# A change to a kernel

A Trainium2 kernel in raw Bass. Each change is traced through the code before it is run; then its result is given, and at the end why.

## The inputs

From the reference program:

~~~python
kernel_name = 'mk_conv_attn_hybrid_d4_conv_nhwc384_r4_58aba1'
~~~

The reference program's inputs, by name, type and shape:

~~~text
x: float32 [8, 16, 16, 96]
L0_conv_w1: float32 [16, 9, 8, 12, 12, 2]
L0_conv_b1: float32 [16, 9, 8, 12, 2]
L0_conv_norm1_w: float32 [96]
L0_conv_norm1_b: float32 [96]
L0_conv_norm2_w: float32 [96]
L0_conv_norm2_b: float32 [96]
L0_conv_mlp_w1: float32 [96, 384]
L0_conv_mlp_b1: float32 [384]
L0_conv_mlp_w2: float32 [384, 96]
L0_conv_mlp_b2: float32 [96]
L1_conv_n1_g: float32 [96]
L1_conv_n1_b: float32 [96]
L1_conv_w_in: float32 [96, 192]
L1_conv_b_in: float32 [192]
L1_conv_k_conv: float32 [3, 3, 1, 192]
L1_conv_on_g: float32 [192]
L1_conv_on_b: float32 [192]
L1_conv_w_out: float32 [192, 96]
L1_conv_b_out: float32 [96]
L1_conv_n2_g: float32 [96]
L1_conv_n2_b: float32 [96]
L1_conv_w1: float32 [96, 384]
L1_conv_b1: float32 [384]
L1_conv_w2: float32 [384, 96]
L1_conv_b2: float32 [96]
L2_attn_w_attn: float32 [96, 288]
L2_attn_w_proj: float32 [96, 96]
L2_ffn_W1: float32 [384, 96]
L2_ffn_b1: float32 [384]
L2_ffn_W2: float32 [96, 384]
L2_ffn_b2: float32 [96]
L3_attn_W_qkv: float32 [96, 288]
L3_attn_W_proj: float32 [96, 96]
L3_attn_b_proj: float32 [96]
L3_ffn_gate_w: float32 [96, 4]
L3_ffn_gate_b: float32 [4]
L3_ffn_w1: float32 [4, 96, 384]
L3_ffn_b1: float32 [4, 384]
L3_ffn_w2: float32 [4, 384, 96]
L3_ffn_b2: float32 [4, 96]
~~~

## The kernel

This version passes the check below. Parts that the changes do not touch are left out, as marked.

~~~python
from contextlib import ExitStack
import numpy as np
import concourse.bass as bass
from concourse import mybir
F32 = mybir.dt.float32
F32R = mybir.dt.float32r
I32 = mybir.dt.int32
BF16 = mybir.dt.bfloat16
ALU = mybir.AluOpType
ACT = mybir.ActivationFunctionType
AX = mybir.AxisListType
B, HH, WW, C = 8, 16, 16, 96
P = 128
TOK = HH * WW
HALVES = TOK // P
# ... lines 16 to 18 left out
CN = IMGS * TOK
# ... lines 20 to 26 left out
GR = GB * BS
# ... lines 28 to 36 left out
KT = 2
KP = len(KEPT) // KT
# ... lines 39 to 44 left out
IMG = PW * (HH + 1)
LEAD = PW + 1
TAPS = [(dy, dx) for dy in (-1, 0, 1) for dx in (-1, 0, 1)]
PE_TAPS = 4
NH, HD = 6, 16
# ... lines 50 to 55 stand in the diff
QG = 5
G1, G2 = HID // QG, C // QG
QB, QEPS = 128.0, 1e-5
QIMGS = QG * (B // QG)
NE = 4
LN_EPS = 1e-5
# ... lines 62 to 68 stand in the diff
        out[name] = (at, at + w)
        at += w
    return out, at
def chunks_of(l):
# ... lines 73 to 75 left out
CONV_DVE = [("update", L0B, 0), ("moments", L1A, 0), ("scale", L1A, 0), ("update", L0B, 1),
            ("moments", L1A, 1), ("scale", L1A, 1), ("update", L0B, 2), ("moments", L1A, 2),
            ("scale", L1A, 2), ("update", L0B, 3), ("moments", L1A, 3), ("scale", L1A, 3),
# ... lines 79 to 83 left out
            ("moments", L1M, 0), ("scale", L1M, 0), ("taps", "m3", 4), ("taps", "m3", 5),
            ("taps", "m3", 6), ("taps", "m3", 7), ("taps", "m3", 8), ("moments", L1M, 1),
            ("taps", "s1", 4), ("taps", "s1", 5), ("scale", L1M, 1), ("update", L1A, 0),
            ("taps", "s1", 6), ("taps", "s1", 7), ("taps", "s1", 8), ("moments", L1B, 0),
            ("update", L1A, 1), ("moments", L1B, 1), ("scale", L1B, 0), ("moments", L1M, 2),
            ("scale", L1B, 1), ("scale", L1M, 2), ("moments", L1M, 3), ("scale", L1M, 3),
            ("update", L1A, 2), ("moments", L1B, 2), ("update", L1A, 3), ("moments", L1B, 3),
            ("scale", L1B, 2), ("scale", L1B, 3), ("update", L1B, 0), ("moments", A2, 0),
            ("scale", A2, 0), ("update", L1B, 1), ("moments", A2, 1), ("scale", A2, 1),
            ("update", L1B, 2), ("moments", A2, 2), ("scale", A2, 2), ("update", L1B, 3),
            ("moments", A2, 3), ("scale", A2, 3)]
CONV_PE = [("turn", L0B, 1), ("up", 0, 0), ("turn", L0B, 2), ("up", 0, 1), ("down", 0, 0),
# ... lines 96 to 99 left out
           ("mix", 0), ("taps", "m3"), ("mix", 1), ("turn_m", 0), ("taps", "s1"), ("loc", "m3"),
           ("loc", "m2"), ("wout", 0), ("turn_m", 1), ("wout", 1), ("loc", "s1"), ("mix", 2),
           ("mix", 3), ("turn", L1B, 1), ("turn_m", 2), ("turn", L1B, 0), ("turn_m", 3),
# ... lines 103 to 106 left out
        ("turn", L1B, 2): 10, "scores": 10}
LN_SEQ = [(l, c) for l in (L0A, L0B) for c in range(CHUNKS)]
LN_SEQ += [x[1:] for x in CONV_DVE if x[0] == "moments"]
SLOTS = [(0, 0), (0, 3), (0, 1), (0, 2), (1, 3), (1, 0), (1, 1), (1, 2)]
# ... lines 111 to 117 stand in the diff
            ("clip", 0): (35, 36), "qgelu": 36, "qdown": 42, ("qmax", 1): (42, 42), ("gamma_max", 1): 45,
            ("gamma_spread", 1): 47, ("clip", 1): (47, 47), "norm2": 49, "scale2": 50, "turn2": 52},
         1: {"turn": 27, "qup": 28, ("qmax", 0): (30, 30), ("gamma_max", 0): 33, ("gamma_spread", 0): 34,
            ("clip", 0): (34, 35), "qgelu": 35, "qdown": 38, ("qmax", 1): (38, 38), ("gamma_max", 1): 39,
# ... lines 122 to 126 left out
def side_bank(what, x, s):
# ... lines 128 to 131 left out
    if what == "gamma_max" and s % QSTEPS == 1:
        return 2
    if what == "gamma_spread" and s % QSTEPS == 0:
        return 7
    return 7 if what in ("down", "turn", "gate_scores") else 6
def quad_at(s, r, lag):
    i = s // QSTEPS - lag
    return i if s % QSTEPS == r and 0 <= i < NQ else None
def stream():
    hooks = {}
    def at(step, *what):
        hooks.setdefault(step, []).append(what)
    at(O["own"], "turn", A2, CHUNKS - 1)
    for j, (a, c) in enumerate(SLOTS):
        base = NI * j
# ... lines 147 to 154 stand in the diff
        at(base + O["proj"], "proj", j)
        at(base + O["norm"], "norm", nxt, c)
        at(base + O["scale"], "scale", nxt, c)
        if nxt != F2:
            at(base + O["turn"], "turn", nxt, c)
        if nxt == MO:
            for what in ("gate_scores", "gate_share", "gate_rank", "gate_norm"):
                at(base + O[what], what, c)
        if nxt == F2:
            chain = CHAIN[c]
            at(base + chain["turn"], "turn", F2, c)
            for k in range(HT):
                at(base + chain["qup"], "qup", c, k)
            n_images = dict(chunks_of(F2))[c] // HALVES
            for n in range(2):
                if n:
                    at(base + chain["qgelu"], "qgelu", c)
                    at(base + chain["qdown"], "qdown", c)
                for im in range(n_images):
                    at(base + chain["qmax", n][im], "qmax", n, c, im)
                for what in ("gamma_max", "gamma_spread"):
                    at(base + chain[what, n], what, n, c)
                for im in range(n_images):
                    at(base + chain["clip", n][im], "clip", n, c, im)
            at(base + chain["norm2"], "norm", A3, c)
            at(base + chain["scale2"], "scale", A3, c)
            at(base + chain["turn2"], "turn", A3, c)
    for e in range(NE):
        at(O["split_w"] + e, "split_w", e)
    for i in range(NE * CHUNKS):
        if i % NE == 0:
            at(STEPS + O["eup"] + 2 * i + O["split_x"], "split_x", i // NE)
        at(STEPS + O["eup"] + 2 * i, "eup", i)
        at(STEPS + O["edown"] + 2 * i, "edown", i)
    return [(s, hooks.get(s, [])) for s in range(max(hooks) + 1)]
LN_SEQ += [h[1:] for _, hooks in stream() for h in hooks if h[0] == "norm"]
GAMMA_SEQ = [h[1:] for _, hooks in stream() for h in hooks if h[0] == "gamma_max"]
LN_NO = {k: n + 1 for n, k in enumerate(LN_SEQ)}
GROUP = {"s": (0, 1), "t": (2, 3, 4, 5)}
def plan_banks():
# ... lines 195 to 219 left out
    for w in CONV_PE:
# ... lines 221 to 226 left out
        elif w[0] == "mix":
            for ho in range(HALVES):
                use((6 if w[1] == 3 else 2) + ho, "mix", w[1], ho)
# ... lines 230 to 241 left out
    for what, k in QKV_BANK.items():
        use(k, what, 0)
    for s, hooks in stream():
        for h in range(2):
            i = quad_at(s, 2 * h, 0)
            if i is not None:
                use_group("s", i, h)
# ... lines 249 to 255 stand in the diff
        if i is not None:
            use_group("t", i)
        for what, *x in hooks:
            if what == "qkv":
                for part, k in QKV_BANK.items():
                    use(k, part, *x)
            if what in ("turn", "turn_o", "turn_n", "qup", "gamma_max", "gamma_spread", "qdown", "gate_scores"):
                use(side_bank(what, x, s), what, *x)
            if what == "proj":
# ... lines 265 to 280 left out
def hybrid_kernel(nc, a, out):
    uses = plan_banks()
    ctx = ExitStack()
    with ctx:
        def sb(name, shape, dt=F32):
            return ctx.enter_context(nc.sbuf_tensor(name, shape, dt))
        def sem(name):
            return ctx.enter_context(nc.semaphore(name))
# ... lines 289 to 291 left out
        at_b, wb = spots(CONST_B)
        const_a, const_b = sb("const_a", [P, wa]), sb("const_b", [P, wb])
        ca = lambda n: const_a[:, at_a[n][0]:at_a[n][1]]
        cb = lambda n: const_b[:, at_b[n][0]:at_b[n][1]]
        ident = ca("ident")
        nmask, krow = ca("nmask"), ca("krow")
        dft = ca("dft").rearrange("p (h n) -> p h n", h=HALVES)
        idft = cb("idft").rearrange("p (k t) -> p k t", k=KT)
        mix = cb("mix").rearrange("p (h t) -> p h t", h=HALVES)
        ident_b, mask_b = sb("ident_b", [P, P], BF16), sb("mask_b", [P, P], BF16)
# ... lines 302 to 307 stand in the diff
        mlp_w1 = [sb(f"mlp_w1_{m}", [P, HID]) for m in range(2)]
        mlp_b1 = [sb(f"mlp_b1_{m}", [P, HT]) for m in range(2)]
        mlp_w2 = [sb(f"mlp_w2_{m}", [P, HT, C]) for m in range(2)]
        bias_row = {l: sb(f"bias_row{l}", [P, C]) for l in (L0B, L1B, F2)}
# ... lines 312 to 330 left out
        normed_t = [sb(f"normed_t{i}", [P, B * TOK]) for i in range(2)]
# ... lines 332 to 334 left out
        arena = sb("arena", [P, 24192])
        class Arena:
            def __init__(self):
                self.at = 0
            def __call__(self, shape, rows=P):
                n = int(np.prod(shape))
                assert self.at + n <= 24192, self.at + n
                v = arena[0:rows, self.at:self.at + n]
# ... lines 343 to 363 left out
        q_t, k_t = ar([2, QT_W]), ar([2, QT_W])
        probs_t = ar([2, STRIPS, 384])
        o_raw = ar([2, QT_W])
# ... lines 367 to 373 left out
        ar.at = max(ar.at, conv_end)
# ... lines 375 to 377 left out
        ar.at = max(ar.at, spec_end)
# ... lines 379 to 387 left out
        top_bits = sb("top_bits", [P, CN], I32)
        bank_filled = [sem(f"bank{i}_filled") for i in range(8)]
        bank_drained = [sem(f"bank{i}_drained") for i in range(8)]
        group_filled = {g: sem(f"group_{g}_filled") for g in GROUP}
        group_drained = {g: sem(f"group_{g}_drained") for g in GROUP}
        x_loaded = [sem(f"x_loaded{c}") for c in range(CHUNKS)]
        const_a_loaded, const_b_loaded = sem("const_a_loaded"), sem("const_b_loaded")
        block_w_loaded = [sem(f"block_w{g}_loaded") for g in range(2)]
        n1_loaded = sem("n1_loaded")
        l0_loaded, l1_loaded, l2_loaded, l3_loaded = (sem(f"l{i}_loaded") for i in range(4))
        q_loaded, stored = sem("q_loaded"), sem("stored")
        stats_ready, moments_ready = sem("stats_ready"), sem("moments_ready")
        eps_added = sem("eps_added")
        rstd_ready, normed_ready = sem("rstd_ready"), sem("normed_ready")
        gap_zero, spec_folded = sem("gap_zero"), sem("spec_folded")
        spec_w_zero, spec_w_rows = sem("spec_w0_zero"), sem("spec_w0_rows")
        spec_w_negated = [sem(f"spec_w{g}_negated") for g in range(2)]
        gain_ready, dc_ready = sem("gain_ready"), sem("dc_ready")
        spec_x_dve = sem("spec_x_dve")
        x_plus_xs, bias_added = sem("x_plus_xs"), sem("bias_added")
        idle_ready = sem("idle_ready")
        ones_ready, bf_ready = sem("ones_ready"), sem("bf_ready")
        sign_summed, sign_centred, sign_ready = sem("sign_summed"), sem("sign_centred"), sem("sign_ready")
        diag_ready, pad_zero, conv_step = sem("diag_ready"), sem("pad_zero"), sem("conv_step")
        kcol_loaded, mixed_rows, o_rows = sem("kcol_loaded"), sem("mixed_rows"), sem("o_rows")
        v_zero, v_pad_ready = sem("v_zero"), sem("v_pad_ready")
        w_heads_zero, w_heads_ready = sem("w_heads_zero"), sem("w_heads_ready")
# ... lines 415 to 420 stand in the diff
        x_split, w_split = sem("x_split"), sem("w_split")
        gate_step, gate_exp_ready = sem("gate_step"), sem("gate_exp_ready")
        def pe_bank(pe, *key):
            k, n, after = uses[key]
# ... lines 425 to 436 left out
        def group_landed(eng, *key):
            g, n, _ = uses[key]
            eng.wait_ge(group_drained[g], n + 1)
        def read_bank(eng, *key):
            k, n, _ = uses[key]
            eng.wait_ge(bank_filled[k], n + 1)
            return bank[k], bank_drained[k]
        def wait_normed(eng, l, c):
            eng.wait_ge(normed_ready, LN_NO[l, c])
        def landed(eng, *key):
            k, n, _ = uses[key]
            eng.wait_ge(bank_drained[k], n + 1)
        tok = lambda t, n=P: slice(P * t, P * t + n)
# ... lines 450 to 473 left out
        def spec_copies(g, b):
            rows = slice(0, 64 + GR)
            return (spec_x[rows, g, :, :, b].rearrange("p q n -> p n q"), bank[b][rows, POS * g:POS * g + POS],
                    block_gain[rows, g, :])
        def spec_pair(g, n, b, images=IMGS):
            rows = slice(0, 64 + GR)
# ... lines 480 to 498 left out
        def _(sp):
# ... lines 500 to 543 left out
            sp.dma_start(e_b2[:, :, :].rearrange("p e c -> p (e c)"),
                         a["L3_ffn_b2"].rearrange("(o e) c -> o (e c)", o=1).broadcast_to([P, NE * C])).then_inc(l3_loaded, 16)
# ... lines 546 to 550 left out
        def _(pe):
# ... lines 552 to 557 left out
            def keep_warm(n, *key):
                ps, _ = pe_bank(pe, *key)
# ... lines 560 to 716 left out
            def qkv(what, j):
# ... lines 718 to 728 left out
                elif what == "qkb":
                    for k in range(2):
                        for im in range(IMGS):
                            mm = nc.tensor.matmul(ps[64 * im:64 * im + 64, TOK * k:TOK * k + TOK],
                                                  w_heads[:, a, k, 4:6, :].rearrange("p h d -> p (h d)"),
                                                  normed_t[l % 2][:, ctok(c, TOK * im + TOK)][:, TOK * im:],
# ... lines 735 to 740 left out
            for what in QKV_BANK:
                qkv(what, 0)
            for s, hooks in stream():
                for h in range(2):
                    i = quad_at(s, 2 * h, 0)
                    if i is None:
                        continue
                    j, col0, heads = quad_of(i)
                    if s == 0:
                        warm = pe_group(pe, "s", 0, 0)[0]
                        for _ in range(WARM["scores"]):
# ... lines 752 to 756 left out
                    banks = pe_group(pe, "s", i, h)
                    for q0, n in ((0, P), (P, TOK)):
                        for e in range(2):
                            rows = slice(64 * h + 32 * e, 64 * h + 32 * e + 32)
                            nc.tensor.matmul(banks[e][:, q0:q0 + n], q_t[rows, j % 2, col0 + q0:col0 + q0 + P],
                                             k_t[rows, j % 2, col0:col0 + n], start=not q0, stop=False)
                    for e in range(2):
                        nc.tensor.matmul(banks[e][:, tok(0)], ident_b[:, :], mask_b[:, :], start=False, stop=False)
                        mm = nc.tensor.matmul(banks[e][:, tok(2)], ident_b[:, :], mask_b[:, :], start=False, stop=True)
                    mm.then_inc(group_filled["s"], 1)
                i = quad_at(s, 1, 1)
                if i is not None:
                    group_landed(pe, "s", i, 1)
                    ps, filled = pe_bank(pe, "nmax_t", i)
# ... lines 771 to 782 stand in the diff
                            mm = nc.tensor.matmul(ps[32 * r:32 * r + 32, P * k:TOK],
                                                  v_sb[:, CT * SLOTS[j][1] + HALVES * im + k, h, :],
                                                  probs_t[:, i % 2, r, TOK * k:TOK + P * k], start=(k == 0), stop=(k == 1))
                    mm.then_inc(filled, 1)
                i = quad_at(s, 3, 1)
                if i is not None:
                    j, col0, heads = quad_of(i)
                    landed(pe, "nmax_t", i)
                    banks = pe_group(pe, "t", i)
# ... lines 792 to 803 stand in the diff
                        for part in QKV_BANK:
                            qkv(part, *x)
                    if what == "turn_o":
                        j, g = x
                        for n in ((2,) if g else (0, 1)):
                            landed(pe, "o", QUADS * j + n)
                        ps, filled = pe_bank(pe, what, j, g)
                        for t in range(2 if g else CT):
                            half, im = divmod(t, IMGS)
                            at = CT + t if g else HALVES * im + half
                            mm = nc.tensor.transpose(ps[:, tok(t)], o_raw[:, j % 2, tok(at)], ident)
                        mm.then_inc(filled, 1)
                    if what == "turn_n":
                        j, = x
                        for g in range(2):
                            landed(pe, "turn_o", j, g)
                        ps, filled = pe_bank(pe, what, j)
                        for t in range(CT):
                            im, half = divmod(t, HALVES)
                            mm = nc.tensor.transpose(ps[0:C, tok(t)], o_norm[:, j % 2, IMGS * half + im, :], ident)
                        mm.then_inc(filled, 1)
                    if what == "proj":
                        j, = x
                        landed(pe, "turn_n", j)
                        pe.wait_ge(o_rows, 2)
                        ps, filled = pe_bank(pe, "down", j)
                        for t in range(CT):
                            mm = nc.tensor.matmul(ps[:, C * t:C * t + C], o_t[:, j % 2, tok(t)],
# ... lines 832 to 853 left out
                    if what == "gamma_spread":
                        k, _ = gamma_no(*x)
# ... lines 856 to 901 left out
        def _(act):
            def turned(l, c, width=CT):
                ps, drained = read_bank(act, "turn", l, c)
                dst = normed_t[l % 2][0:C, ctok(c, P * width)]
                if l in affine:
                    g, b = affine[l]
                    nc.scalar.activation(dst, ps[0:C, 0:P * width], ACT.Identity, bias=b[:, :],
                                         scale=g[:, :]).then_inc(drained, 1)
                else:
                    nc.scalar.activation(dst, ps[0:C, 0:P * width], ACT.Copy).then_inc(drained, 1)
# ... lines 912 to 914 left out
            for v in pad:
                nc.scalar.activation(v, idle_w[:, 0:1].broadcast_to([P, v.shape[-1]]), ACT.Copy).then_inc(pad_zero, 1)
            act.wait_ge(const_a_loaded, 16)
            act.wait_ge(gain_ready, 2)
            for b in SPEC_ACT:
# ... lines 920 to 925 left out
                for im in range(IMGS):
                    _, drained = read_bank(act, "dft", b + im)
                    dst, src, gain = spec_pair(1, GB - 1, b + im, 1)
                    nc.scalar.activation(dst, src, ACT.Identity, scale=gain).then_inc(drained, 1)
            act.wait_ge(block_w_loaded[0], 16)
            dst, src = spec_w_copy(0)
            nc.scalar.activation(dst, src, ACT.Copy, scale=-1.0).then_inc(spec_w_negated[0], 1)
            def spec_back(k):
                ps, drained = read_bank(act, "spec_t", k, 0)
                nc.scalar.activation(spec_ot[:, k, 0:OH, :].rearrange("p o m -> p (o m)"),
                                     ps[0:KROWS, 0:64 * OH], ACT.Copy).then_inc(drained, 1)
            for n in range(0, SBANKS, 2):
                if n == SBANKS - 1:
                    spec_back(0)
                ps, drained = read_bank(act, "spec", n)
# ... lines 941 to 947 left out
            for j, h in ((0, 0), (1, 0), (1, 1), (2, 0), (2, 1)):
                ps, drained = read_bank(act, "inv", 2 * j + h)
                nc.scalar.activation(inv_out(h, j), inv_bank(ps, j), ACT.Copy).then_inc(drained, 1)
            act.wait_ge(l0_loaded, 16 * L0_DMAS)
            turned(L0B, 0)
            for what, *args in CONV_PE:
                x = args[0] if args else None
                if what == "up":
                    m, c = args
                    for k in range(HT):
                        ps, drained = read_bank(act, "up", m, c, k)
# ... lines 959 to 964 left out
                elif what == "win":
# ... lines 966 to 968 left out
                    ps, drained = read_bank(act, "win", x, 0)
# ... lines 970 to 974 left out
                    ps, drained = read_bank(act, "win", x, 1)
# ... lines 976 to 979 left out
                elif what == "loc":
                    ps, drained = read_bank(act, "loc", x)
                    n = int(x[1])
                    for im in range(IMGS):
                        if x[0] == "m":
                            src = ps[:, tok(HALVES * im, HALVES * P)].rearrange("p (h c) -> p h c", h=HALVES)
                            last = nc.scalar.activation(loc[:, :, IMGS * n + im, 0:P], src, ACT.Copy)
                        else:
                            src = ps[:, tok(HALVES * im, HALVES * P)].rearrange("p (h k c) -> p h k c",
                                                                               h=HALVES, k=2)
                            b = 2 * IMGS * n + im
                            last = nc.scalar.activation(loc[:, :, b:b + IMGS + 1:IMGS, P:INNER], src, ACT.Copy)
                    last.then_inc(drained, 1)
                elif what == "turn_m":
                    for k in range(2):
                        ps, drained = read_bank(act, "turn_m", x, k)
                        nc.scalar.activation(mixed_t[k][0:C, ctok(x)], ps[0:C, :], ACT.Identity,
                                             bias=on_b[:, k:k + 1], scale=on_g[:, k:k + 1]).then_inc(drained, 1)
            def qkv(j):
                a, c = SLOTS[j]
                ps, drained = read_bank(act, "qa", j)
                nc.scalar.activation(q_t[:, j % 2, 0:CN], ps[:, :], ACT.Copy).then_inc(drained, 1)
                ps, drained = read_bank(act, "ka", j)
                nc.scalar.activation(k_t[:, j % 2, 0:CN], ps[:, :], ACT.Identity, bias=krow).then_inc(drained, 1)
                ps, drained = read_bank(act, "qkb", j)
                nc.scalar.activation(q_t[:, j % 2, CN:QT_W], ps[:, 0:TOK], ACT.Copy)
                nc.scalar.activation(k_t[:, j % 2, CN:QT_W], ps[:, TOK:CN], ACT.Identity, bias=krow).then_inc(drained, 1)
                ps, drained = read_bank(act, "v", j)
                if j == 0:
                    act.wait_ge(v_pad_ready, 1)
                nc.scalar.activation(v_sb[:, CT * c:CT * c + CT].rearrange("p t h d -> p (t h) d")[:, :, 0:HD],
# ... lines 1011 to 1016 stand in the diff
                    nc.scalar.activation(probs_t[:, i % 2], psum[:, 2:2 + STRIPS, 0:384], ACT.Exp
                                         ).then_inc(group_drained["t"], 1)
# ... lines 1019 to 1029 stand in the diff
                        nc.scalar.activation(o_t[0:C, j % 2, :], ps[0:C, :], ACT.Copy).then_inc(drained, 1)
                    if what == "turn":
                        l, c = x
                        turned(l, c, dict(chunks_of(l))[c])
                    if what == "qup":
                        c, k = x
                        n = TOK * len(images(c))
                        ps, drained = read_bank(act, what, c, k)
                        nc.scalar.activation(qy1[:, k, 0:n], ps[:, 0:n], ACT.Identity,
                                             bias=qb1[:, k:k + 1]).then_inc(drained, 1)
                    if what == "qgelu":
                        for im, b in enumerate(images(*x)):
                            act.wait_ge(qclip, b + 1)
                            nc.scalar.activation(qh[:, :, tok(HALVES * im, TOK)], qy1[:, :, tok(HALVES * im, TOK)],
                                                 ACT.Gelu, scale=qscale[:, 0, 0, b:b + 1]).then_inc(qh_ready, 1)
# ... lines 1045 to 1049 left out
                    if what == "eup":
                        i, = x
                        for k in range(HT):
                            ps, drained = read_bank(act, what, i, k)
# ... lines 1054 to 1056 left out
        def _(dve):
# ... lines 1058 to 1081 left out
            def norm(l, c, src):
# ... lines 1083 to 1088 left out
            def update(l, c):
                ps, drained = read_bank(dve, "down", l, c)
# ... lines 1091 to 1106 left out
            def mean_signs():
                ps, drained = read_bank(dve, "sign_means")
                nc.vector.tensor_scalar(qmean[:, 0, :], ps[:, 0:QG], 1.0 / (G1 * C), None, ALU.mult)
                nc.vector.tensor_scalar(qmean[:, 1, :], ps[:, QG:2 * QG], 1.0 / (G2 * HID), None,
                                        ALU.mult).then_inc(drained, 1)
# ... lines 1112 to 1122 left out
            for c in range(CHUNKS):
# ... lines 1124 to 1127 left out
                if c == 1:
# ... lines 1129 to 1131 left out
                    nc.vector.tensor_tensor(block_gain[:, :, :], nmask.unsqueeze(1).broadcast_to(every),
                                            n1[:, 0].unsqueeze(2).broadcast_to(every), ALU.mult).then_inc(gain_ready, 1)
# ... lines 1134 to 1138 left out
            for b in SPEC_DVE:
                ps, drained = read_bank(dve, "dft", b)
# ... lines 1141 to 1150 left out
            nc.vector.tensor_scalar(v, v, -1.0, None, ALU.mult).then_inc(spec_w_negated[1], 1)
# ... lines 1152 to 1156 left out
            def spec_back(k):
                ps, drained = read_bank(dve, "spec_t", k, 1)
                nc.vector.tensor_copy(spec_ot[:, k, OH:BS, :].rearrange("p o m -> p (o m)"),
                                      ps[0:KROWS, 0:64 * OH]).then_inc(drained, 1)
            for n in range(1, SBANKS, 2):
                ps, drained = read_bank(dve, "spec", n)
# ... lines 1163 to 1170 left out
            ps, drained = read_bank(dve, "inv", 1)
# ... lines 1172 to 1180 left out
            def conv_tap(u, n):
                k, first = int(u[0] == "s"), IMGS * int(u[1])
                dy, dx = TAPS[n]
                for im in range(IMGS):
                    dst = conv[k][:, first + im, :].rearrange("p (y x) -> p y x", x=WW)
                    src = window(k, first + im, dy, dx)
                    if n == PE_TAPS:
                        ps, drained = read_bank(dve, "taps", u, im)
                        nc.vector.scalar_tensor_tensor(dst, src, kcol[k][:, n:n + 1],
                                                       ps[:, 0:TOK].rearrange("p (y x) -> p y x", x=WW),
                                                       ALU.mult, ALU.add).then_inc(drained, 1)
# ... lines 1192 to 1196 left out
                    nc.vector.scalar_tensor_tensor(dst, src, kcol[k][:, n:n + 1], dst,
                                                   ALU.mult, ALU.add).then_inc(conv_step, 1)
            def mixed_tile(c):
                banks = [bank[uses["mix", c, ho][0]] for ho in range(HALVES)]
                return lambda t: banks[t % HALVES][:, INNER * (t // HALVES):INNER * (t // HALVES) + INNER]
            for what, *x in CONV_DVE:
# ... lines 1203 to 1214 left out
                if what == "scale":
                    l, c = x
                    scaled(l, c, mixed_tile(c) if l == L1M else x_tile(c))
                    if l == L1M:
                        dve.wait_ge(normed_ready, LN_NO[L1M, c])
                        for ho in range(HALVES):
                            dve.sem_inc(bank_drained[uses["mix", c, ho][0]], 1)
# ... lines 1222 to 1227 left out
            def split(hi, lo, v, done, n):
# ... lines 1229 to 1235 left out
                nc.vector.tensor_scalar(top, v.bitcast(I32), -4096, None, ALU.bitwise_and).then_inc(done, 1)
# ... lines 1237 to 1239 left out
            def gate_scores(c):
                sc, g1 = score[:, CT * c:CT * c + CT, :], gate1[:, CT * c:CT * c + CT]
                ps, drained = read_bank(dve, "gate_scores", c)
# ... lines 1243 to 1259 left out
            def gate_rank(c):
                sc, g1, gt, ge, gr, spread = gate_views(c)
                pairs = lambda v: v.rearrange("p t (i j) -> p t i j", i=NE)
                rank = lambda k: cb("rank")[:, NE * NE * k:NE * NE * (k + 1)].unsqueeze(1).broadcast_to(
# ... lines 1264 to 1282 left out
            for s, hooks in stream():
# ... lines 1284 to 1293 left out
                if i is not None:
                    j, col0, _ = quad_of(i)
                    ps, drained = read_bank(dve, "nmax_t", i)
                    v = q_t[:, j % 2, col0:col0 + TOK]
                    nc.vector.tensor_tensor(v, ps[:, 0:TOK], v, ALU.add).then_inc(drained, 1)
                for what, *x in hooks:
                    if what == "turn_o":
                        j, g = x
                        ps, drained = read_bank(dve, what, j, g)
# ... lines 1303 to 1311 left out
                    if what == "proj":
                        j, = x
                        a, c = SLOTS[j]
                        ps, drained = read_bank(dve, "down", j)
# ... lines 1316 to 1325 left out
                    if what == "qmax":
# ... lines 1327 to 1330 left out
                        elif im == 0:
                            w = HALVES * len(images(c))
                            ps, drained = read_bank(dve, "qdown", c)
# ... lines 1334 to 1342 left out
                    if what == "gamma_max":
                        k, _ = gamma_no(*x)
                        w = len(images(x[1]))
                        ps, drained = read_bank(dve, what, *x)
# ... lines 1347 to 1352 left out
                        nc.vector.tensor_scalar(qdiag[0:w, k, IMGS:IMGS + w], ident[0:w, 0:w], qmax1[0:w, k:k + 1], CLIP / QB,
                                                ALU.mult, ALU.mult).then_inc(qchain, 1)
                        dve.wait_ge(qchain, 4 * k + 3)
                        nc.vector.tensor_scalar(qdiag[0:w, k, 0:w], ident[0:w, 0:w], qrec[0:w, k:k + 1], QB,
                                                ALU.mult, ALU.mult).then_inc(qchain, 1)
                    if what == "gamma_spread":
                        n, c = x
                        w = len(images(c))
                        ps, drained = read_bank(dve, what, n, c)
                        scales = qscale[:, n, :, IMGS * c:IMGS * c + w]
                        nc.vector.tensor_copy(scales[:, 0:2], ps[:, 0:2 * w].rearrange("p (k b) -> p k b", k=2))
                        nc.vector.tensor_scalar(scales[:, 2], ps[:, w:2 * w], -1.0, None, ALU.mult).then_inc(drained, 1)
                        landed(dve, what, n, c)
                    if what == "clip":
                        n, c, im = x
                        b = images(c)[im]
                        scale, top, low = (qscale[:, n, k, b:b + 1] for k in range(3))
# ... lines 1370 to 1372 left out
                        else:
# ... lines 1374 to 1376 left out
                            nc.vector.scalar_tensor_tensor(xt, v, scale, xt, ALU.mult, ALU.add).then_inc(qclip2, 1)
# ... lines 1378 to 1397 left out
                    if what == "edown":
# ... lines 1399 to 1407 left out
                        ps, drained = read_bank(dve, what, i)
# ... lines 1409 to 1417 left out
        def _(pool):
# ... lines 1419 to 1439 left out
            def head_columns():
# ... lines 1441 to 1444 left out
                for i in range(2):
                    for k, scale in enumerate((HD ** -0.5, 1.0)):
                        nc.gpsimd.tensor_scalar(w_heads[0:C, i, k, :, 0:HD],
                                                w_qkv[i][0:C, C * k:C * k + C].rearrange("p (h d) -> p h d", d=HD),
                                                scale, None, ALU.mult).then_inc(w_heads_ready, 1)
# ... lines 1450 to 1465 left out
            nc.gpsimd.memset(gap[0:1, 0:TILES:HALVES, :, 0:GB], float(TOK) ** 0.5).then_inc(gap_zero, 1)
# ... lines 1467 to 1488 left out
            pool.wait_ge(spec_folded, 3)
            for v in PADDED[len(normed_t):]:
                nc.gpsimd.memset(v[C:P], 0.0).then_inc(pad_rows, 1)
            pool.wait_ge(pad_rows, len(PADDED))
# ... lines 1493 to 1498 stand in the diff
            for n in range(SBANKS):
                landed(pool, "spec", n)
            pool.wait_ge(kcol_loaded, 16)
            for k in range(2):
                for n in range(PE_TAPS):
                    nc.gpsimd.tensor_scalar(tap_diag[:, k, n, :], ident, kcol[k][:, n:n + 1], None,
                                            ALU.mult).then_inc(diag_ready, 1)
# ... lines 1506 to 1514 left out
            landed(pool, "down", L1A, CHUNKS - 1)
            pool.wait_ge(rstd_ready, LN_NO[A2, CHUNKS - 1])
            nc.gpsimd.memset(o_t[C:P], 0.0).then_inc(o_rows, 1)
            pool.wait_ge(o_rows, 1)
# ... lines 1519 to 1525 stand in the diff
                        bias_after(*x)
                    if what == "gate_norm":
                        c, = x
                        t, no = slice(CT * c, CT * c + CT), MOE_CHUNKS.index(c)
                        pool.wait_ge(gate_step, GATE_STEPS * (no + 1))
                        for e in range(NE):
# ... lines 1532 to 1534 left out
                            nc.gpsimd.tensor_tensor(dst, e_b2[:, e, :].unsqueeze(1).broadcast_to([P, CT, C]),
                                                    gates[:, t, e:e + 1].broadcast_to([P, CT, C]),
                                                    ALU.mult).then_inc(bias_sum_step, 1)
# ... lines 1538 to 1541 left out
def constants():
    f = np.float64
    at_a, wa = spots(CONST_A)
    at_b, wb = spots(CONST_B)
    ca, cb = np.zeros((P, wa), f), np.zeros((P, wb), f)
    y, x = np.divmod(np.arange(TOK), WW)
    kh, kw = np.array(FREQS).T
    angle = 2 * np.pi * (np.outer(y, kh) / HH + np.outer(x, kw) / WW)
    norm = float(TOK) ** -0.5
    dft = np.concatenate([np.cos(angle), -np.sin(angle)], 1) * norm
    twice = np.where((kw == 0) | (kw == WW // 2), 1.0, 2.0)
    idft = np.stack([np.cos(angle) * twice * norm, -np.sin(angle) * twice * norm], 2)
    back = idft[:, NF:].copy()
    for n in range(0, NF, HH // 2):
        back[:, n, 1] = idft[:, n, 0]
    back = back.reshape(TOK, 2 * KP * KT).T
    near = lambda d: 0.25 * 0.4 * 0.6 ** np.abs(d) * np.where(d == 0, 2.0, 1.0)
    dy, dx = y[:, None] - y[None, :], x[:, None] - x[None, :]
    mixer = np.eye(TOK) + near(dx) * (dy == 0) + near(dy) * (dx == 0)
    cut = lambda m, at, n: m[:, at[n][0]:at[n][1]]
    cut(ca, at_a, "ident")[:] = np.eye(P)
    for g in range(2):
        for n in range(GB):
            cut(ca, at_a, "nmask")[64 * g + BS * n:64 * g + BS * n + BS, n] = 1
    for n in range(GB):
        cut(ca, at_a, "nmask")[GR + n, n] = 1
    cut(ca, at_a, "krow")[HD::32] = 1
# ... lines 1569 to 1574 stand in the diff
    cut(cb, at_b, "mix")[:] = mixer.reshape(HALVES, P, TOK).transpose(1, 0, 2).reshape(P, -1)
    return {"const_a": ca.astype(np.float32), "const_b": cb.astype(np.float32)}
def laid_out(inputs):
    a = dict(inputs)
    kh, kw = np.array(FREQS).T
    w = np.asarray(a.pop("L0_conv_w1"))[kh, kw].transpose(1, 2, 0, 3, 4).reshape(2, GR, POS * BINS)
    b = np.asarray(a.pop("L0_conv_b1"))[kh, kw].transpose(1, 0, 2, 3).reshape(2, GB, POS * BINS)
    a["spec_w0"] = np.concatenate([w[0], b[0]]).reshape(GR + GB, POS, BINS)
    turned = w[1].reshape(GR, POS, BS, 2)[..., ::-1].reshape(GR, POS * BINS)
    a["spec_w1"] = np.concatenate([w[1], b[1], np.zeros((64 - GR - GB, POS * BINS), w.dtype), turned]
                                  ).reshape(64 + GR, POS, BINS)
    a["qw1_t"] = np.asarray(a.pop("L2_ffn_W1")).T
    a["qw2_t"] = np.asarray(a.pop("L2_ffn_W2")).T.reshape(HT, P, C).transpose(1, 0, 2)
    n1 = np.zeros((P, 2, 2), np.float32)
    for k, name in enumerate(("L0_conv_norm1_w", "L0_conv_norm1_b")):
        v = np.asarray(a.pop(name)).reshape(2, GR).T
# ... lines 1591 to 1594 left out
    w, b = np.asarray(a.pop("L1_conv_w_out")), np.asarray(a.pop("L1_conv_b_out"))
    a["w_out"] = np.zeros((P, 2, C), np.float32)
    a["w_out"][0:C] = w.reshape(2, C, C).transpose(1, 0, 2)
    a["w_out"][C, 1] = b
    a["w_proj"] = np.zeros((P, 2, C), np.float32)
    for i, name in enumerate(("L2_attn_w_proj", "L3_attn_W_proj")):
        a["w_proj"][0:C, i] = np.asarray(a.pop(name))
    a["w_proj"][C, 1] = np.asarray(a.pop("L3_attn_b_proj"))
    k_conv = np.asarray(a.pop("L1_conv_k_conv")).reshape(9, INNER).T
    a["kcol"] = np.stack([k_conv[0:P], np.concatenate([k_conv[P:], k_conv[P:]])], 1)
    a["x"] = np.asarray(a["x"]).reshape(TILES, P, C).transpose(1, 0, 2)
# ... lines 1606 to 1619 left out
~~~

## The check

Each version is built for the chip and then run in the instruction-level simulator with its race detector on. The run must end, and the outputs must be finite and agree with the reference within bounds. A version can fail by a data race, a semaphore race, a deadlock, NaN or inf, wrong values, a read of memory that it has not written, or a refusal by the build. The simulator fills memory that was never written with NaN and refuses most reads of bytes that still belong to an earlier tile.

## Change 1, to the kernel above

~~~diff
--- before.py
+++ after.py
@@ -50,6 +50,7 @@
 STRIPS = 4
 QUADS = 3
 QSTEPS = 4
+VALUE_AT, VALUE_LAG = 3, 2
 NI = QUADS * QSTEPS
 QT_W = 3 * TOK
 NEG = -1e30
@@ -62,7 +63,7 @@
 L0A, L0B, L1A, L1M, L1B, A2, F2, A3, MO = range(9)
 MLP_NORM = (L0B, L1B)
 CONST_A = {"ident": 128, "nmask": 4, "krow": 1, "dft": HALVES * 2 * POS}
-CONST_B = {"mask": 128, "rank": 32, "idft": KT * TOK, "mix": HALVES * TOK}
+CONST_B = {"mask": P, "keep": P, "rank": 32, "idft": KT * TOK, "mix": HALVES * TOK}
 def spots(widths):
     at, out = 0, {}
     for name, w in widths.items():
@@ -111,7 +112,7 @@
 STEPS = NI * len(SLOTS)
 NQ = QUADS * len(SLOTS)
 MOE_CHUNKS = [c for a, c in SLOTS if a == 1]
-O = {"own": 1, "qkv": -4, ("turn_o", 0): 15, ("turn_o", 1): 19, "turn_n": 20, "proj": 23, "norm": 23, "scale": 25,
+O = {"own": 1, "qkv": -4, ("turn_o", 0): 16, ("turn_o", 1): 20, "turn_n": 21, "proj": 24, "norm": 24, "scale": 25,
      "turn": 27, "gate_scores": 31, "gate_share": 32, "gate_rank": 32, "gate_norm": 32, "split_w": 50, "split_x": -4,
      "eup": 1, "edown": 4}
 CHAIN = {0: {"turn": 27, "qup": 28, ("qmax", 0): (29, 30), ("gamma_max", 0): 33, ("gamma_spread", 0): 35,
@@ -147,8 +148,6 @@
         nxt = MO if a else F2 if c in dict(chunks_of(F2)) else A3
         if j:
             at(base + O["qkv"], "qkv", j)
-        for g in range(QUADS):
-            at(base + QSTEPS * (g + 2) + 2, "evac_o", j, g)
         for g in range(2):
             at(base + O["turn_o", g], "turn_o", j, g)
         at(base + O["turn_n"], "turn_n", j)
@@ -249,7 +248,7 @@
         i = quad_at(s, 1, 1)
         if i is not None:
             use(6, "nmax_t", i)
-        i = quad_at(s, 1, 2)
+        i = quad_at(s, VALUE_AT, VALUE_LAG)
         if i is not None:
             use(7, "o", i)
         i = quad_at(s, 3, 1)
@@ -302,6 +301,7 @@
         ones = sb("ones", [P, P])
         idle_act = sb("idle_act", [P, 1])
         idle_w = sb("idle_w", [P, 256], BF16)
+        keep = sb("keep", [P, P], I32)
         n1 = sb("n1", [P, 2, 2])
         block_gain, block_dc = sb("block_gain", [P, 2, GB]), sb("block_dc", [P, 2, GB])
         affine = {l: (sb(f"g{l}", [C, 1]), sb(f"b{l}", [C, 1])) for l in (L0B, L1A, L1B)}
@@ -415,6 +415,7 @@
         o_rec_ready = sem("o_rec_ready")
         bias_sum_step, bias_sum_added = sem("bias_sum_step"), sem("bias_sum_added")
         nmax_zero, pad_rows = sem("nmax_zero"), sem("pad_rows")
+        probs_masked, keep_ready = sem("probs_masked"), sem("keep_ready")
         PADDED = (*normed_t, *mlp_w1, w_in, sign1, *w_qkv, gate_w, e_w1)
         qmax_ready, qchain, qclip, qh_ready, qclip2 = (sem("qmax_ready"), sem("qchain"), sem("qclip"),
                                                        sem("qh_ready"), sem("qclip2"))
@@ -771,12 +772,12 @@
                     for t in range(HALVES):
                         mm = nc.tensor.transpose(ps[:, tok(t)], nmax[:, i % 2, t, :], ident)
                     mm.then_inc(filled, 1)
-                i = quad_at(s, 1, 2)
+                i = quad_at(s, VALUE_AT, VALUE_LAG)
                 if i is not None:
                     j, _, heads = quad_of(i)
                     if i % QUADS == 0:
                         landed(pe, "v", j)
-                    group_landed(pe, "t", i)
+                    pe.wait_ge(probs_masked, i + 1)
                     ps, filled = pe_bank(pe, "o", i)
                     for k in range(2):
                         for r, (im, h) in enumerate(heads):
@@ -792,12 +793,9 @@
                     for k0, n in ((0, TOK), (P, P)):
                         for r in range(STRIPS):
                             rows = slice(32 * r, 32 * r + 32)
-                            nc.tensor.matmul(banks[r][:, TOK * (k0 > 0):TOK * (k0 > 0) + n],
+                            mm = nc.tensor.matmul(banks[r][:, TOK * (k0 > 0):TOK * (k0 > 0) + n],
                                              k_t[rows, j % 2, col0 + k0:col0 + k0 + P],
-                                             q_t[rows, j % 2, col0 + k0:col0 + TOK], start=not k0, stop=False)
-                    for r in range(STRIPS):
-                        nc.tensor.matmul(banks[r][:, tok(0)], mask_b[:, :], ident_b[:, :], start=False, stop=False)
-                        mm = nc.tensor.matmul(banks[r][:, tok(2)], mask_b[:, :], ident_b[:, :], start=False, stop=True)
+                                             q_t[rows, j % 2, col0 + k0:col0 + TOK], start=not k0, stop=k0 > 0)
                     mm.then_inc(group_filled["t"], 1)
                 for what, *x in hooks:
                     if what == "qkv":
@@ -1011,6 +1009,12 @@
                                      ps[:, 0:CT * C].rearrange("p (n d) -> p n d", d=HD), ACT.Copy).then_inc(drained, 1)
             qkv(0)
             for s, hooks in stream():
+                i = quad_at(s, VALUE_AT, VALUE_LAG)
+                if i is not None:
+                    j, g = divmod(i, QUADS)
+                    ps, drained = read_bank(act, "o", i)
+                    nc.scalar.activation(o_raw[:, j % 2, TOK * g:TOK * g + TOK], ps[:, 0:TOK], ACT.Copy
+                                         ).then_inc(drained, 1)
                 i = quad_at(s, 3, 1)
                 if i is not None:
                     act.wait_ge(group_filled["t"], uses["t", i][1] + 1)
@@ -1019,11 +1023,6 @@
                 for what, *x in hooks:
                     if what == "qkv":
                         qkv(*x)
-                    if what == "evac_o":
-                        j, g = x
-                        ps, drained = read_bank(act, "o", QUADS * j + g)
-                        nc.scalar.activation(o_raw[:, j % 2, TOK * g:TOK * g + TOK], ps[:, 0:TOK], ACT.Copy
-                                             ).then_inc(drained, 1)
                     if what == "turn_n":
                         j, = x
                         ps, drained = read_bank(act, what, j)
@@ -1493,6 +1492,7 @@
             pool.wait_ge(const_b_loaded, 16)
             nc.gpsimd.tensor_copy(ident_b[:, :], ident).then_inc(bf_ready, 1)
             nc.gpsimd.tensor_copy(mask_b[:, :], cb("mask")).then_inc(bf_ready, 1)
+            nc.gpsimd.tensor_copy(keep[:, :], cb("keep")).then_inc(keep_ready, 1)
             pool.wait_ge(l0_loaded, 16 * L0_DMAS)
             for c in range(CHUNKS):
                 add_bias(L0B, c)
@@ -1519,7 +1519,14 @@
             nc.gpsimd.memset(o_t[C:C + 1], 1.0).then_inc(o_rows, 1)
             pool.wait_ge(o_rows, 2)
             pool.wait_ge(l3_loaded, 16 * L3_DMAS)
-            for _, hooks in stream():
+            pool.wait_ge(keep_ready, 1)
+            for s, hooks in stream():
+                i = quad_at(s, 3, 1)
+                if i is not None:
+                    group_landed(pool, "t", i)
+                    v = probs_t[:, i % 2].rearrange("p r (b q) -> p r b q", q=P)[:, :, 0:3:2, :].bitcast(I32)
+                    nc.gpsimd.tensor_tensor(v, v, keep[:, :].unsqueeze(1).unsqueeze(1).broadcast_to([P, STRIPS, 2, P]),
+                                            ALU.mult).then_inc(probs_masked, 1)
                 for what, *x in hooks:
                     if what == "norm":
                         rstd_of(*x)
@@ -1569,6 +1576,7 @@
     cut(ca, at_a, "dft")[:] = dft.reshape(HALVES, P, 2 * POS).transpose(1, 0, 2).reshape(P, -1)
     above = np.where(np.arange(P)[None, :] > np.arange(P)[:, None], NEG, 0.0)
     cut(cb, at_b, "mask")[:] = above
+    cut(cb, at_b, "keep")[:] = above.T == 0
     i, j = np.divmod(np.arange(NE * NE), NE)
     cut(cb, at_b, "rank")[:] = np.concatenate([j < i, j > i])[None, :]
     cut(cb, at_b, "idft")[0:KROWS] = back.reshape(KT, KROWS, TOK).transpose(1, 0, 2).reshape(KROWS, -1)
~~~

### Trace

1. Hunks in order.
 - `VALUE_AT, VALUE_LAG = 3, 2` are new constants.
 - `CONST_B` gains `"keep": P`.
 - `O` moves `turn_o` 15/19 to 16/20, `turn_n` 20 to 21, `proj` and `norm` 23 to 24; `scale` 25 and `turn` 27 stay.
 - The `evac_o` hooks go. `plan_banks` puts `o` (bank 7) at `quad_at(s, 3, 2)`.
 - There is a new SBUF tile `keep` [128,128] I32, and new semaphores `probs_masked` and `keep_ready`.
 - PE: the value block moves, and its wait is now `probs_masked >= i + 1` in place of `group_landed(pe, "t", i)`. The t-group mask matmuls go (banks 2..5).
 - ACT drains `o` at the head of its step.
 - Pool fills `keep` and multiplies `probs_t` by it. The host constant is `above.T == 0`.

2. Is the mask orientation right? The removed matmul had `mask_b` stationary and `ident_b` moving, so it added out[m,n] = mask[n,m] = above.T[m,n] to keys m, queries n. `keep` is 1 where above.T is 0. Same orientation. The float 1.0/0.0 values become int 1/0 through `tensor_copy` into an I32 tile.

3. Are the right columns masked? The removed adds hit `tok(0)` = 0:128 and `tok(2)` = 256:384. The view `(b q)` with q=128 makes b = 0,1,2, and `0:3:2` takes 0 and 2. Columns 128:256 are keys 0..127 against queries 128..255, all causal. Shapes: v [128,4,2,128] with steps 384, 256, 1; keep broadcast to [128,4,2,128] with steps 0, 0, 1. Three free dims each, element-aligned, in SBUF, as Pool requires.

4. Does an integer multiply of float bits damage values? The Trainium skill on GPSIMD states exactness for an int32 add only and puts the ordinary elementwise path in fp32. Suppose bits go through fp32. For values below 2.0 the pattern is below 2^30, where fp32 spacing is at most 64, so the error is at most 32 ulp, about 4e-6 relative. 1.0 = 0x3F800000 is a multiple of 64 and survives exactly. The kept probabilities are at most about 1, since the max in `nmax` still comes from the masked s group. A factor of 0 gives bits 0, which is 0.0, even for a large or infinite pattern. The denominator, if taken from the same `probs_t` matmul, sees the same numbers. Harmless under either semantics.

5. Can Exp now yield inf above the diagonal? The row max covers causal keys only, so a non-causal score may exceed it. Overflow needs an excess near 88; normed inputs and the `HD ** -0.5` scale make that improbable.

6. PSUM flags of the t group. Per bank r: k0=0 writes 0:256 with start=True, then k0=128 writes 256:384 with start=False, stop=True. `first_mm` cleared the bank's bits, so the second write overwrites clear columns. Each bank r takes row tile r only, so no two row tiles share a bank. The increment rides on the last matmul (r=3), and matmuls complete in program order.

7. `probs_t` buffers by hand. t(i) and exp(i) are at step 4i+7, mask(i) on Pool at 4i+7, value(i) on PE at 4i+11.
 - i=0: exp 7, mask 7, value 11. i=1: 11, 11, 15, buffer 1. i=2 writes buffer 0 at step 15, after value(0) at 11.
 - In step 11 PE issues value(0) before t(1); in step 15 value(1) before t(2). exp(2) waits `group_filled["t"]` of t(2), which completes after value(0), which itself waited for mask(0). This closes WAR and WAW.
 - Middle: i=12, t and mask at 55, value at 59; exp(14) at 63.
 - Last: i=23, t and mask at 99, value at 103, inside a stream reaching at least 84+32=116.
 The removed wait's role, ordering the exp write before PE's read, passes through Pool: `group_landed(pool, "t", i)`, then `probs_masked`. That semaphore has one incrementer.

8. Is `keep` ready? Pool waits `const_b_loaded`, copies, increments `keep_ready`, and does `pool.wait_ge(keep_ready, 1)` before the stream. The Q7 cores each use their own partitions and the wait covers the rest.

9. Bank 7 and `o_raw`. PE fills o(i) at 4i+11 and ACT drains at the same step, before exp(i+1) and hooks. A `turn` at offset 27 or `gate_scores` at 31 follows `o` in the same step in PE, ACT/DVE and plan order alike. `turn_o` g=0 needs o(3j+1), offset 15, and is at 16; g=1 needs o(3j+2), offset 19, and is at 20. o(3(j+2)) overwrites `o_raw[j%2]` at offset 35 after PE passed both transposes.

10. `v_sb` is read later now. Chunk 3 belongs to slots 1 and 4: last read 12+19=31, rewrite at 48-4=44. Chunk 0: slots 0 and 5, 19 against 56. Clear.

11. Bank 6. At offset 20 `turn_o` and qkv(j+2) share a step; at 21 `nmax_t` precedes `turn_n`; at 28 qup precedes turn_o(j+1,0). Each filling order is the hook order that the plan also walks, and ACT and DVE drain in it. At 21 DVE drains `nmax_t` without needing `turn_n`, so no cycle appears. The plan's inner lines are left out.

12. `normed_ready` is counted by `LN_NO`, so scale order must equal norm order. Slot norms are at 24 and scales at 25, a gap of one as in printed `norm2` 49, `scale2` 50. The slot of j+2 has norm 48 and scale 49, ahead of the chain's 49 and 50. Consistent.

13. Can Pool's new duty deadlock? mask(i) at 4i+7 is needed at PE 4i+11. Pool's norm hook at 24 waits for DVE moments after PE's `proj` at 24; PE reaches 24 needing only mask(3), Pool step 19, and PE 27 needs mask(4), Pool step 23. mask(5) at 27 follows the rstd at 24. No cycle. Before the stream Pool waits for `l3_loaded`; PE now needs Pool from step 11 rather than from the first norm. Were SP to hold L3 loads for stream progress, this would hang; SP's waits are left out.

14. Space: 512 B for `keep` and 512 B for wider `const_b` per partition. The total cannot be formed from the printed lines.

15. Weighing. No printed fault was met. The riskiest new access is Pool's in-place write of `probs_t[:, i % 2]` between ACT and PE, closed by `group_landed(pool, "t", i)` on one side and `pe.wait_ge(probs_masked, i + 1)` on the other. Remaining doubt lies in the hidden L3 load waits, unseen space and the builder's view of an int32 multiply on Pool. The version is forecast to pass.

Verdict before the run: it passes the check (chance of passing: 79 in 100).

### Result

The version passed the check.

## Why change 1 passed

A near version produced NaN or inf:

~~~text
NonfiniteError: arena has 16384 nonfinite elements, 50%
~~~

From that version to this one:

~~~diff
--- before.py
+++ after.py
@@ -302,5 +302,5 @@
         idle_act = sb("idle_act", [P, 1])
         idle_w = sb("idle_w", [P, 256], BF16)
-        keep = cb("keep").bitcast(I32)
+        keep = sb("keep", [P, P], I32)
         n1 = sb("n1", [P, 2, 2])
         block_gain, block_dc = sb("block_gain", [P, 2, GB]), sb("block_dc", [P, 2, GB])
@@ -416,5 +416,5 @@
         bias_sum_step, bias_sum_added = sem("bias_sum_step"), sem("bias_sum_added")
         nmax_zero, pad_rows = sem("nmax_zero"), sem("pad_rows")
-        probs_masked = sem("probs_masked")
+        probs_masked, keep_ready = sem("probs_masked"), sem("keep_ready")
         PADDED = (*normed_t, *mlp_w1, w_in, sign1, *w_qkv, gate_w, e_w1)
         qmax_ready, qchain, qclip, qh_ready, qclip2 = (sem("qmax_ready"), sem("qchain"), sem("qclip"),
@@ -1493,4 +1493,5 @@
             nc.gpsimd.tensor_copy(ident_b[:, :], ident).then_inc(bf_ready, 1)
             nc.gpsimd.tensor_copy(mask_b[:, :], cb("mask")).then_inc(bf_ready, 1)
+            nc.gpsimd.tensor_copy(keep[:, :], cb("keep")).then_inc(keep_ready, 1)
             pool.wait_ge(l0_loaded, 16 * L0_DMAS)
             for c in range(CHUNKS):
@@ -1519,4 +1520,5 @@
             pool.wait_ge(o_rows, 2)
             pool.wait_ge(l3_loaded, 16 * L3_DMAS)
+            pool.wait_ge(keep_ready, 1)
             for s, hooks in stream():
                 i = quad_at(s, 3, 1)
@@ -1524,5 +1526,5 @@
                     group_landed(pool, "t", i)
                     v = probs_t[:, i % 2].rearrange("p r (b q) -> p r b q", q=P)[:, :, 0:3:2, :].bitcast(I32)
-                    nc.gpsimd.tensor_tensor(v, v, keep.unsqueeze(1).unsqueeze(1).broadcast_to([P, STRIPS, 2, P]),
+                    nc.gpsimd.tensor_tensor(v, v, keep[:, :].unsqueeze(1).unsqueeze(1).broadcast_to([P, STRIPS, 2, P]),
                                             ALU.mult).then_inc(probs_masked, 1)
                 for what, *x in hooks:
@@ -1575,5 +1577,5 @@
     above = np.where(np.arange(P)[None, :] > np.arange(P)[:, None], NEG, 0.0)
     cut(cb, at_b, "mask")[:] = above
-    keep = np.where(above.T < 0, 0, 1).astype(np.int32)
+    cut(cb, at_b, "keep")[:] = above.T == 0
     i, j = np.divmod(np.arange(NE * NE), NE)
     cut(cb, at_b, "rank")[:] = np.concatenate([j < i, j > i])[None, :]
~~~

The version holds because the table that Pool multiplies by is really written. `cut(cb, at_b, "keep")[:] = above.T == 0` stores 1.0 where key ≤ query, and `nc.gpsimd.tensor_copy(keep[:, :], cb("keep"))` turns that into integer 1 or 0. Integer 1 leaves a probability as it is, up to the rounding that step 4 bounds if the product goes through fp32; integer 0 makes it 0.0. ACT's Exp is ordered before Pool by `group_landed(pool, "t", i)`, and Pool before PE by `pe.wait_ge(probs_masked, i + 1)`.

In the near version the host line was `keep = np.where(above.T < 0, 0, 1).astype(np.int32)`. It binds a local that no printed line of `constants` uses, so the `"keep"` columns keep the zeros of `np.zeros((P, wb), f)`. `cb("keep").bitcast(I32)` then reads integer 0, and the product clears columns 0:128 and 256:384 of every strip.

Queries 0 to 127 have only block 0, so they lose every probability. Queries 128 to 255 keep the block at 128:256. A softmax sum of 0 for exactly half the queries likely gives a nonfinite reciprocal, which fits "50%". The normalising lines are left out, so the arena tile named by the message is likely, not certain. The deciding rule comes from the code: a constant is what the host writes into its columns.

On a chip. No chip run of this version is shown, and a pass in the simulator leaves that open.

The trace in hindsight. The forecast was right. Steps 2 and 3 decided it: orientation of `above.T == 0` against the removed matmul, blocks 0 and 2 selected, and float 1.0/0.0 converted to integers. Steps 7 and 8 close the ordering.



The pass settles, for the simulator, step 13's possible hang on L3 loads and step 14's space. It also shows that step 4's integer multiply and step 5's possible overflow did no harm that the check sees; it does not tell which multiply semantics the simulator uses. Steps 11, 13 and 14 rested partly on left-out lines, and step 5 on a guess about score size. Step 2 took the table's values from the host line, the place where the near version broke, but did not say that an unfilled table would zero whole softmax sums.

To carry over. When an additive mask is replaced by a multiply with a host table, check that the table is written into the uploaded constant, that its values have the type in which the engine reads them, and that every row still keeps a nonzero sum.
